# A change to a kernel

A Trainium2 kernel in raw Bass. Each change is traced through the code before it is run; then its result is given, and at the end why.

## The inputs

The reference program's inputs, by name, type and shape:

~~~text
x: float32 [64, 128, 384]
adj: float32 [64, 128, 128]
L0_gnn_W_left: float32 [2, 384, 384]
L0_gnn_W_right: float32 [2, 384, 384]
L0_gnn_W_lin: float32 [2, 384, 384]
L0_gnn_b_lin: float32 [2, 384]
L0_gnn_ln_a: float32 [2, 384]
L0_gnn_ln_b: float32 [2, 384]
L1_gnn_Wq: float32 [384, 384]
L1_gnn_Wk: float32 [384, 384]
L1_gnn_Wv: float32 [384, 384]
L1_gnn_bv: float32 [384]
L1_gnn_Wo: float32 [384, 384]
L1_gnn_bo: float32 [384]
~~~

## The kernel

This version passes the check below. Parts that the changes do not touch are left out, as marked.

~~~python
from contextlib import ExitStack
import concourse.bass as bass
from concourse import mybir
from concourse.alu_op_type import AluOpType as ALU
ACT = mybir.ActivationFunctionType
F32 = mybir.dt.float32
F16 = mybir.dt.float16
AX = mybir.AxisListType.X
P = 128
BU = 2
COLS = BU * P
HEADS = 12
GROUPS = 4
# ... lines 14 to 19 left out
class Unit:
    def __init__(self, n, half, parity):
        self.n, self.half, self.parity = n, half, parity
    @property
    def first(self):
        return isinstance(self.n, int) and self.n == 0
def even(k):
# ... lines 27 to 32 stand in the diff
    def at(self, unit, name, back=0):
        return (unit.n - back) * len(self.names) + self.names.index(name) + 1
class Banks:
    def __init__(self, first, uses, by_act, by_dve, filled, act_took, dve_took):
        self.first, self.uses = first, uses
        self.filled = Steps(filled, uses)
        self.act_took = Steps(act_took, [u for u in uses if by_act(u)])
        self.dve_took = Steps(dve_took, [u for u in uses if by_dve(u)])
    def bank(self, use):
        return self.first + self.uses.index(use) % 4
    def before(self, use):
        k = self.uses.index(use)
        if k >= 4:
            return self.uses[k - 4], 0
        return [other for j, other in enumerate(self.uses) if j % 4 == k][-1], 1
def graph_net_kernel(nc, x, adj, weights, rows, cols, out):
    N, S, H = x.shape
    assert S == P and H % P == 0
    HC = H // P
    D = H // HEADS
    UNITS = N // BU
    LOOPS = (UNITS - 2) // 2
    assert UNITS == 2 * LOOPS + 2 and HC * GROUPS == HEADS and D * GROUPS == P
# ... lines 56 to 60 left out
    out_u = out.rearrange("(u b) s h -> u s b h", b=BU)
    with ExitStack() as ctx:
        def sb(name, shape, dt=F32):
            return ctx.enter_context(nc.sbuf_tensor(name, shape, dt))
        def sem(name):
            return ctx.enter_context(nc.semaphore(name))
# ... lines 67 to 85 left out
        lin = sb("lin", [P, BU, H + 1])
# ... lines 87 to 103 left out
        x1 = sb("x1", [P, BU, H])
# ... lines 105 to 110 left out
        probs = sb("probs", [P, BU, HEADS, P])
# ... lines 112 to 118 left out
        prob_scale = sb("prob_scale", [P, BU, HEADS])
# ... lines 120 to 127 left out
        result = sb("result", [P, BU, H])
        x_loaded = [sem(f"x_loaded{p}") for p in range(2)]
        adj_loaded = [sem(f"adj_loaded{p}") for p in range(2)]
        weight_loaded = [sem(f"weight_loaded{k}") for k in range(3)]
        rows_loaded = sem("rows_loaded")
        weight_hi_ready = sem("weight_hi_ready")
        weight_ready = sem("weight_ready")
        const_set = sem("const_set")
        consts_ready = sem("consts_ready")
        rows_ready = sem("rows_ready")
        l0 = Banks(
            0,
            ["xT0", "xT1"]
            + [s for l in range(2) for s in (
                [f"m{l}_0", f"m{l}_1", f"m{l}_2", f"lin{l}_0", f"u{l}", f"lin{l}_1", f"ctx{l}_0", f"ctx{l}_1"]
                + (["hT0", "hT1"] if l == 0 else []))],
            lambda u: u[0] in "xmhc",
            lambda u: u[0] in "xmluc",
            sem("l0_filled"), sem("l0_act_took"), sem("l0_dve_took"))
        masks_ready = Steps(sem("masks_ready"), ["masks"])
        scores_ready = Steps(sem("scores_ready"), ["layer0", "layer1"])
        exp_ready = Steps(sem("exp_ready"), ["layer0", "layer1"])
        att_ready = Steps(sem("att_ready"), ["layer0", "layer1"])
        var_ready = Steps(sem("var_ready"), ["layer0", "layer1", "x1"])
        root_ready = Steps(sem("root_ready"), ["layer0", "layer1", "x1"])
        coef_ready = Steps(sem("coef_ready"), ["layer0", "layer1", "x1"])
        hT_ready = Steps(sem("hT_ready"), ["hi", "lo"])
        affine_step = Steps(sem("affine_step"), ["scaled", "shifted"])
        x1_ready = Steps(sem("x1_ready"), ["x1"])
        l0_own = Steps(sem("l0_own"), [f"{s}{l}" for l in range(2) for s in ("stats", "spread", "scale")]
                       + ["y", "ystats", "ymoments"])
        l1 = Banks(
            4,
            ["xT0", "xT1", "qk0", "qk1", "qk2"] + [f"s{b}_{g}" for b in range(BU) for g in range(GROUPS)]
            + ["v0", "v1"] + [f"pT{b}_{c}" for b in range(BU) for c in range(HC)] + ["oT0", "oT1", "y0", "y1"],
            lambda u: u[0] in "xqpo",
            lambda u: u[0] in "xqsvoy",
            sem("l1_filled"), sem("l1_act_took"), sem("l1_dve_took"))
        residual_ready = Steps(sem("residual_ready"), ["residual"])
# ... lines 167 to 173 stand in the diff
        result_ready = Steps(sem("result_ready"), ["result"])
        result_stored = sem("result_stored")
        l1_own = Steps(sem("l1_own"), ["nonzero0", "live0", "nonzero1", "live1", "inverse0", "inverse1",
                                       "stats2", "moments2"])
        def loads(unit):
            return 16 * unit.half + 16
        def bank0(use, a=0, b=512):
            return psum[:, l0.bank(use), a:b]
        def bank1(use, a=0, b=512):
            return psum[:, l1.bank(use), a:b]
        block = ctx.enter_context(nc.Block())
        @block.sync
        def _(sp):
            def load_x(p, n):
# ... lines 188 to 201 stand in the diff
                if w >= 3:
                    sp.wait_ge(weight_ready, w - 2)
                sp.dma_start(stage[:, w % 3, :], weights[:, w]).then_inc(weight_loaded[w % 3], 16)
                if w == 1:
                    sp.dma_start(row[:, :, :], rows.partition_broadcast(P)).then_inc(rows_loaded, 16)
                    sp.dma_start(ln_col[:, :, :], cols).then_inc(rows_loaded, 16)
# ... lines 208 to 220 stand in the diff
            def bank_free(banks, unit, use):
                old, back = banks.before(use)
                if back and unit.first:
                    return
                if old in banks.act_took.names:
                    pe.wait_ge(banks.act_took.sem, banks.act_took.at(unit, old, back))
                if old in banks.dve_took.names:
                    pe.wait_ge(banks.dve_took.sem, banks.dve_took.at(unit, old, back))
            def split_product(o, lhs, rhs, terms):
                last = None
                for t in range(terms):
                    for n, (lh, rh) in enumerate(((0, 0), (0, 1), (1, 0))):
                        last = pe.matmul(o, lhs(lh, t), rhs(rh, t), start=(t == 0 and n == 0),
# ... lines 234 to 248 left out
            def l0_xT(u):
                pe.wait_ge(x_loaded[u.parity], loads(u))
                pe.wait_ge(adj_loaded[u.parity], loads(u))
                transpose_rows(l0, u, ("xT0", "xT1"), x_nat[:, u.parity], adj_nat[:, u.parity])
            def l0_m(u, l, c):
                if c == 0 and l == 0:
                    pe.wait_ge(l0.act_took.sem, l0.act_took.at(u, "xT1"))
                    pe.wait_ge(l0.dve_took.sem, l0.dve_took.at(u, "xT1"))
# ... lines 257 to 265 left out
            def l0_lin(u, l, b):
                use = f"lin{l}_{b}"
                bank_free(l0, u, use)
                split_product(bank0(use, 0, H), lambda h, t: hT_half[h][:, t, b * P:(b + 1) * P],
                              lambda h, t: w_half[h][:, LIN[l], t, :], HC).then_inc(l0.filled.sem, 1)
            def l0_u(u, l):
                use = f"u{l}"
                pe.wait_ge(l0.act_took.sem, l0.act_took.at(u, f"m{l}_2"))
                pe.wait_ge(l0.dve_took.sem, l0.dve_took.at(u, f"m{l}_2"))
# ... lines 275 to 281 left out
                last.then_inc(l0.filled.sem, 1)
            def l0_ctx(u, l):
                pe.wait_ge(att_ready.sem, att_ready.at(u, f"layer{l}"))
                pe.wait_ge(l0.dve_took.sem, l0.dve_took.at(u, f"lin{l}_1"))
                for b in range(BU):
                    use = f"ctx{l}_{b}"
                    bank_free(l0, u, use)
                    pe.matmul(bank0(use, 0, H + 1), attT[:, b, :], lin[:, b, :], start=True,
                              stop=True).then_inc(l0.filled.sem, 1)
            def l0_hT(u):
                pe.wait_ge(l0.act_took.sem, l0.act_took.at(u, "ctx0_1"))
                pe.wait_ge(l0.dve_took.sem, l0.dve_took.at(u, "ctx0_1"))
                transpose_rows(l0, u, ("hT0", "hT1"), z)
            def l1_xT(u):
                pe.wait_ge(x1_ready.sem, x1_ready.at(u, "x1"))
                transpose_rows(l1, u, ("xT0", "xT1"), x1)
            def l1_qk(u, c):
                if c == 0:
                    pe.wait_ge(l1.act_took.sem, l1.act_took.at(u, "xT1"))
                    pe.wait_ge(l1.dve_took.sem, l1.dve_took.at(u, "xT1"))
# ... lines 302 to 307 left out
                last.then_inc(l1.filled.sem, 1)
            def l1_s(u, b):
                if b == 0:
                    pe.wait_ge(l1.act_took.sem, l1.act_took.at(u, "qk2"))
                    pe.wait_ge(l1.dve_took.sem, l1.dve_took.at(u, "qk2"))
                for g0 in (0, 2):
                    for g in (g0, g0 + 1):
                        bank_free(l1, u, f"s{b}_{g}")
                    for c in range(HC):
                        for n, (lh, rh) in enumerate(((0, 0), (0, 1), (1, 0))):
                            for g in (g0, g0 + 1):
# ... lines 319 to 324 left out
                                if c == HC - 1 and n == 2:
                                    mm.then_inc(l1.filled.sem, 1)
            def l1_v(u, b):
                use = f"v{b}"
                bank_free(l1, u, use)
# ... lines 330 to 336 stand in the diff
                    for k in range(4):
                        last = pe.transpose(bank1(use, k * P, (k + 1) * P), probs[:, b, 4 * c + k, :], ident[:, :])
                    last.then_inc(l1.filled.sem, 1)
            def l1_oT(u, b):
                use = f"oT{b}"
                pe.wait_ge(l1.act_took.sem, l1.act_took.at(u, f"pT{b}_{HC - 1}"))
                if b == 0:
                    pe.wait_ge(l1.dve_took.sem, l1.dve_took.at(u, "v1"))
# ... lines 345 to 351 left out
                last.then_inc(l1.filled.sem, 1)
            def l1_y(u, b):
                use = f"y{b}"
                pe.wait_ge(l1.act_took.sem, l1.act_took.at(u, f"oT{b}"))
                pe.wait_ge(l1.dve_took.sem, l1.dve_took.at(u, f"oT{b}"))
# ... lines 357 to 392 stand in the diff
            for l in range(2):
                pe.wait_ge(weight_ready, LIN[l])
                for c in range(HC):
                    l0_m(a, l, c)
                pe.wait_ge(weight_ready, LIN[l] + 1)
                l0_lin(a, l, 0)
                l0_u(a, l)
                l0_lin(a, l, 1)
# ... lines 401 to 411 stand in the diff
                l1_qk(b, c)
            l1_s(b, 0)
# ... lines 414 to 425 stand in the diff
                return t[:, 2 * k:2 * k + n, :].rearrange("p c n -> p (c n)")
            def weight_high(w):
# ... lines 428 to 430 left out
            def l0_xT(u):
                act.wait_ge(l0.filled.sem, l0.filled.at(u, "xT0"))
                act.activation(flat(hT_hi, 0, 2), bank0("xT0"), ACT.Copy).then_inc(l0.act_took.sem, 1)
                act.wait_ge(l0.filled.sem, l0.filled.at(u, "xT1"))
                act.activation(flat(hT_hi, 1, 1), bank0("xT1", 0, COLS), ACT.Copy)
                act.activation(adjT[:, :, :].rearrange("p b n -> p (b n)"), bank0("xT1", COLS), ACT.Copy)\
                   .then_inc(l0.act_took.sem, 1)
            def l0_m(u, l, c):
                act.wait_ge(l0.filled.sem, l0.filled.at(u, f"m{l}_{c}"))
                act.activation(m_hi[:, c].rearrange("p s n -> p (s n)"), bank0(f"m{l}_{c}"), ACT.Copy)\
                   .then_inc(l0.act_took.sem, 1)
            def l0_exp(u, l):
                act.wait_ge(scores_ready.sem, scores_ready.at(u, f"layer{l}"))
                act.activation(expT[:, :, :], scoreT[:, :, :], ACT.Exp, scale=1.0 / (W_SCALE * TEMPER))\
                   .then_inc(exp_ready.sem, 1)
            def l0_norm(u, l):
                act.wait_ge(coef_ready.sem, coef_ready.at(u, f"layer{l}"))
                for b in range(BU):
                    act.activation(z[:, b, :], bank0(f"ctx{l}_{b}", 0, H), ACT.Identity,
                                   bias=ln_shift[:, b:b + 1], scale=ln_scale[:, b:b + 1])\
                       .then_inc(l0.act_took.sem, 1)
            def l0_hT(u):
                for k, use in enumerate(("hT0", "hT1")):
                    act.wait_ge(l0.filled.sem, l0.filled.at(u, use))
                    for c in range(2 * k, min(2 * k + 2, HC)):
                        last = act.activation(h_T[:, c, :], bank0(use, c % 2 * COLS, (c % 2 + 1) * COLS), ACT.Relu,
                                              bias=ln_col[:, 1, c:c + 1], scale=ln_col[:, 0, c:c + 1])
                    last.then_inc(l0.act_took.sem, 1)
            def l0_x1(u):
                act.wait_ge(coef_ready.sem, coef_ready.at(u, "x1"))
                for b in range(BU):
                    last = act.activation(x1[:, b, :], y[:, b, :], ACT.Identity,
                                          bias=ln_shift[:, b:b + 1], scale=ln_scale[:, b:b + 1])
                last.then_inc(x1_ready.sem, 1)
            def l1_xT(u):
                for k, use in enumerate(("xT0", "xT1")):
                    n = 2 - k
                    act.wait_ge(l1.filled.sem, l1.filled.at(u, use))
                    act.activation(flat(xT_hi, k, n), bank1(use, 0, n * COLS), ACT.Copy).then_inc(l1.act_took.sem, 1)
            def l1_qk(u, c):
                act.wait_ge(l1.filled.sem, l1.filled.at(u, f"qk{c}"))
                act.activation(qk_hi[:, c].rearrange("p s n -> p (s n)"), bank1(f"qk{c}"), ACT.Copy)\
                   .then_inc(l1.act_took.sem, 1)
# ... lines 474 to 483 stand in the diff
                    act.wait_ge(l1.filled.sem, l1.filled.at(u, f"pT{b}_{c}"))
                    act.activation(probsT[:, b, 4 * c:4 * c + 4, :].rearrange("p k n -> p (k n)"),
                                   bank1(f"pT{b}_{c}"), ACT.Copy).then_inc(l1.act_took.sem, 1)
            def l1_oT(u, b):
                act.wait_ge(l1.filled.sem, l1.filled.at(u, f"oT{b}"))
                act.activation(oT_hi[:, b].rearrange("p c n -> p (c n)"), bank1(f"oT{b}", 0, H), ACT.Copy)\
                   .then_inc(l1.act_took.sem, 1)
            def l1_result(u):
                act.wait_ge(coef2_ready.sem, coef2_ready.at(u, "y2"))
                if not u.first:
                    act.wait_ge(result_stored, 16 * u.n)
                for b in range(BU):
# ... lines 496 to 528 stand in the diff
            a = even(0)
            l0_xT(a)
            for c in range(HC):
                l0_m(a, 0, c)
# ... lines 533 to 535 left out
            l0_norm(a, 0)
            l0_hT(a)
            for c in range(HC):
                l0_m(a, 1, c)
# ... lines 540 to 563 stand in the diff
                return t[:, 2 * k:2 * k + n, :].rearrange("p c n -> p (c n)")
            def weight_low(w):
                dve.wait_ge(weight_hi_ready, w + 1)
                dve.scalar_tensor_tensor(out=w_lo[:, w].rearrange("p c n -> p (c n)"), in0=stage[:, w % 3, :],
                                         scalar=W_SCALE, in1=w_hi[:, w].rearrange("p c n -> p (c n)"),
                                         op0=ALU.mult, op1=ALU.subtract).then_inc(weight_ready, 1)
            def low_half(banks, unit, use, lo, hi, n):
                dve.wait_ge(banks.act_took.sem, banks.act_took.at(unit, use))
                dve.tensor_tensor(lo, psum[:, banks.bank(use), 0:n], hi, ALU.subtract)\
                   .then_inc(banks.dve_took.sem, 1)
            def l0_xT(u):
                for k, use in enumerate(("xT0", "xT1")):
                    low_half(l0, u, use, flat(hT_lo, k, 2 - k), flat(hT_hi, k, 2 - k), (2 - k) * COLS)
            def l0_m(u, l, c):
                low_half(l0, u, f"m{l}_{c}", m_lo[:, c].rearrange("p s n -> p (s n)"),
                         m_hi[:, c].rearrange("p s n -> p (s n)"), 2 * COLS)
            def l0_lin(u, l, b):
                dve.wait_ge(l0.filled.sem, l0.filled.at(u, f"lin{l}_{b}"))
                dve.tensor_tensor(lin[:, b, 0:H], bank0(f"lin{l}_{b}", 0, H), row[:, B_LIN[l], :], ALU.add)\
                   .then_inc(l0.dve_took.sem, 1)
            def l0_scores(u, l):
# ... lines 585 to 593 left out
            def l0_att(u, l):
                dve.wait_ge(exp_ready.sem, exp_ready.at(u, f"layer{l}"))
                dve.tensor_tensor(attT[:, :, :], expT[:, :, :], adjT[:, :, :], ALU.mult).then_inc(att_ready.sem, 1)
            def l0_stats(u, l):
# ... lines 598 to 611 left out
            def l0_coef(u, l):
# ... lines 613 to 621 left out
            def l0_hT(u):
                dve.wait_ge(l0.act_took.sem, l0.act_took.at(u, "hT1"))
                dve.tensor_copy(hT_hi[:, :, :], h_T[:, :, :]).then_inc(hT_ready.sem, 1)
                dve.wait_ge(hT_ready.sem, hT_ready.at(u, "hi"))
                dve.tensor_tensor(hT_lo[:, :, :], h_T[:, :, :], hT_hi[:, :, :], ALU.subtract)\
                   .then_inc(hT_ready.sem, 1)
            def l0_y(u):
# ... lines 629 to 639 left out
            def l0_y_coef(u):
                dve.wait_ge(root_ready.sem, root_ready.at(u, "x1"))
                dve.tensor_copy(ln_scale[:, :], root[:, :])
                dve.scalar_tensor_tensor(out=ln_shift[:, :], in0=moments[:, :, 0], scalar=-1.0, in1=root[:, :],
                                         op0=ALU.mult, op1=ALU.mult).then_inc(coef_ready.sem, 1)
# ... lines 645 to 647 left out
            def l1_qk(u, c):
                low_half(l1, u, f"qk{c}", qk_lo[:, c].rearrange("p s n -> p (s n)"),
                         qk_hi[:, c].rearrange("p s n -> p (s n)"), 2 * COLS)
            def l1_scores(u, b):
                if b == 0:
                    dve.wait_ge(adj_loaded[u.parity], loads(u))
                bias = adj_nat[:, u.parity, b, :].unsqueeze(1).to_broadcast([P, HC, P])
                for g in range(GROUPS):
                    use = f"s{b}_{g}"
                    dve.wait_ge(l1.filled.sem, l1.filled.at(u, use))
                    dve.scalar_tensor_tensor(out=probs[:, b, g * HC:(g + 1) * HC, :],
# ... lines 659 to 664 stand in the diff
                dve.tensor_reduce(minimum[:, b, :], probs[:, b, :, :], AX, ALU.min)\
                   .then_inc(extrema_ready.sem, 1)
                dve.wait_ge(extrema_ready.sem, extrema_ready.at(u, f"graph{b}"))
# ... lines 668 to 673 left out
            def l1_prob_scale(u, b):
                dve.wait_ge(probs_ready.sem, probs_ready.at(u, f"graph{b}"))
                dve.reciprocal(inverse_sum[:, b, :], prob_sum[:, b, :]).then_inc(l1_own.sem, 1)
                dve.wait_ge(l1_own.sem, l1_own.at(u, f"inverse{b}"))
                dve.scalar_tensor_tensor(out=prob_scale[:, b, :], in0=live[:, b, :], scalar=1.0 / W_SCALE,
                                         in1=inverse_sum[:, b, :], op0=ALU.mult, op1=ALU.mult)\
                   .then_inc(prob_scale_ready.sem, 1)
            def l1_v(u, b):
                dve.wait_ge(l1.filled.sem, l1.filled.at(u, f"v{b}"))
                dve.tensor_tensor(v[:, b, :], bank1(f"v{b}", 0, H), row[:, BV, :], ALU.add)\
                   .then_inc(l1.dve_took.sem, 1)
            def l1_oT(u, b):
                low_half(l1, u, f"oT{b}", oT_lo[:, b].rearrange("p c n -> p (c n)"),
                         oT_hi[:, b].rearrange("p c n -> p (c n)"), H)
            def l1_y(u, b):
                if b == 0:
                    dve.wait_ge(residual_ready.sem, residual_ready.at(u, "residual"))
                dve.wait_ge(l1.filled.sem, l1.filled.at(u, f"y{b}"))
                dve.scalar_tensor_tensor(out=y2[:, b, :], in0=bank1(f"y{b}", 0, H), scalar=1.0 / W_SCALE,
                                         in1=residual[:, b, :], op0=ALU.mult, op1=ALU.add)\
                   .then_inc(l1.dve_took.sem, 1)
            def l1_stats(u):
                dve.wait_ge(l1.dve_took.sem, l1.dve_took.at(u, "y1"))
# ... lines 697 to 702 left out
                   .then_inc(var2_ready.sem, 1)
            def l1_coef(u):
# ... lines 705 to 751 stand in the diff
            dve.wait_ge(rows_loaded, 32)
            for r in (*B_LIN, BV):
                last = dve.tensor_scalar(row[:, r, :], row[:, r, :], W_SCALE, None, ALU.mult)
# ... lines 755 to 757 left out
            l0_xT(a)
            for c in range(HC):
                l0_m(a, 0, c)
            for w in range(3, 6):
# ... lines 762 to 767 stand in the diff
                        weight_low(w)
                l0_lin(a, l, 0)
                l0_scores(a, l)
# ... lines 771 to 786 stand in the diff
            for g in range(BU):
                l1_scores(b, g)
                l1_extrema(b, g)
            l1_v(b, 0)
# ... lines 791 to 802 stand in the diff
                pool.wait_ge(l0.act_took.sem, l0.act_took.at(u, "xT1"))
                pool.tensor_tensor(side_mask[:, :, 0, :], adjT[:, :, :],
                                   tri_left[:, :].unsqueeze(1).to_broadcast([P, BU, P]), ALU.mult)
                pool.tensor_tensor(side_mask[:, :, 1, :], adj_nat[:, u.parity, :, :],
                                   tri_right[:, :].unsqueeze(1).to_broadcast([P, BU, P]), ALU.mult)\
                    .then_inc(masks_ready.sem, 1)
            def l0_root(u, l):
                pool.wait_ge(var_ready.sem, var_ready.at(u, f"layer{l}"))
                pool.tensor_tensor(root[:, :], moments[:, :, 1], half_power[:, :], ALU.pow)\
                    .then_inc(root_ready.sem, 1)
            def l0_affine(u):
                pool.wait_ge(l0.act_took.sem, l0.act_took.at(u, "ctx1_1"))
                pool.tensor_tensor(scaled[:, :, :], z[:, :, :],
                                   row[:, LN_A1:LN_A1 + 1, :].to_broadcast([P, BU, H]), ALU.mult)\
                    .then_inc(affine_step.sem, 1)
                pool.wait_ge(affine_step.sem, affine_step.at(u, "scaled"))
                pool.tensor_tensor(shifted[:, :, :], scaled[:, :, :],
                                   row[:, LN_B1:LN_B1 + 1, :].to_broadcast([P, BU, H]), ALU.add)\
                    .then_inc(affine_step.sem, 1)
            def l0_y_root(u):
                pool.wait_ge(var_ready.sem, var_ready.at(u, "x1"))
                pool.tensor_tensor(root[:, :], spread[:, :], minus_half_power[:, :], ALU.pow)\
                    .then_inc(root_ready.sem, 1)
            def l1_residual(u):
                pool.wait_ge(x1_ready.sem, x1_ready.at(u, "x1"))
                if not u.first:
                    pool.wait_ge(l1.dve_took.sem, l1.dve_took.at(u, "y1", back=1))
                pool.tensor_tensor(residual[:, :, :], x1[:, :, :],
                                   row[:, BO:BO + 1, :].to_broadcast([P, BU, H]), ALU.add)\
                    .then_inc(residual_ready.sem, 1)
            def l1_scale_probs(u, b):
# ... lines 834 to 854 stand in the diff
            pool.memset(half_power[:, :], 0.5)
            pool.memset(minus_half_power[:, :], -0.5).then_inc(const_set, 1)
# ... lines 857 to 864 left out
            a = even(0)
            pool.wait_ge(rows_ready, 1)
            pool.wait_ge(adj_loaded[a.parity], loads(a))
# ... lines 868 to 883 stand in the diff
    import numpy as np
# ... lines 885 to 888 left out
    H = x.shape[-1]
    HC = H // 128
# ... lines 891 to 906 left out
~~~

## The check

Each version is built for the chip and then run in the instruction-level simulator with its race detector on. The run must end, and the outputs must be finite and agree with the reference within bounds. A version can fail by a data race, a semaphore race, a deadlock, NaN or inf, wrong values, a read of memory that it has not written, or a refusal by the build. The simulator fills memory that was never written with NaN and refuses most reads of bytes that still belong to an earlier tile.

## Change 1, to the kernel above

~~~diff
--- before.py
+++ after.py
@@ -27,6 +27,8 @@
     return Unit(2 * k, k, 0)
 def odd(k):
     return Unit(2 * k + 1, k, 1)
+def following(unit):
+    return even(unit.half + 1) if unit.parity else odd(unit.half)
 class Steps:
     def __init__(self, sem, names):
         self.sem, self.names = sem, names
@@ -167,7 +169,7 @@
         extrema_ready = Steps(sem("extrema_ready"), ["graph0", "graph1"])
         probs_ready = Steps(sem("probs_ready"), ["graph0", "graph1"])
         prob_scale_ready = Steps(sem("prob_scale_ready"), ["graph0", "graph1"])
-        probs_scaled = Steps(sem("probs_scaled"), ["graph0", "graph1"])
+        probs_scaled = [Steps(sem(f"probs_scaled{b}"), [f"graph{b}"]) for b in range(BU)]
         var2_ready = Steps(sem("var2_ready"), ["y2"])
         root2_ready = Steps(sem("root2_ready"), ["y2"])
         coef2_ready = Steps(sem("coef2_ready"), ["y2"])
@@ -188,14 +190,16 @@
                 sp.dma_start(x_nat[:, p, :, :], x_u[n]).then_inc(x_loaded[p], 16)
             def load_adj(p, n):
                 sp.dma_start(adj_nat[:, p, :, :], adj_u[n]).then_inc(adj_loaded[p], 16)
-            def phase(a, b, load):
-                if load:
-                    sp.wait_ge(coef_ready.sem, coef_ready.at(b, "x1"))
-                    load_x(1 - a.parity, a.n + 1)
-                    sp.wait_ge(l1.dve_took.sem, l1.dve_took.at(b, "s1_3"))
-                    load_adj(1 - a.parity, a.n + 1)
-                sp.wait_ge(result_ready.sem, result_ready.at(b, "result"))
-                sp.dma_start(out_u[b.n], result[:, :, :]).then_inc(result_stored, 16)
+            def store(c):
+                sp.wait_ge(result_ready.sem, result_ready.at(c, "result"))
+                sp.dma_start(out_u[c.n], result[:, :, :]).then_inc(result_stored, 16)
+            def phase(a, b, c):
+                sp.wait_ge(coef_ready.sem, coef_ready.at(b, "x1"))
+                load_x(1 - a.parity, a.n + 1)
+                if c is not None:
+                    store(c)
+                sp.wait_ge(l1.dve_took.sem, l1.dve_took.at(b, "s1_3"))
+                load_adj(1 - a.parity, a.n + 1)
             load_x(0, 0)
             load_adj(0, 0)
             for w in range(MATS):
@@ -208,13 +212,13 @@
                 if w == 2:
                     load_x(1, 1)
                     load_adj(1, 1)
-            phase(odd(0), even(0), True)
+            phase(odd(0), even(0), None)
             with sp.Fori(0, LOOPS - 1) as i:
-                phase(even(i + 1), odd(i), True)
-                phase(odd(i + 1), even(i + 1), True)
-            phase(even(LOOPS), odd(LOOPS - 1), True)
-            phase(odd(LOOPS), even(LOOPS), False)
-            phase(None, odd(LOOPS), False)
+                phase(even(i + 1), odd(i), even(i))
+                phase(odd(i + 1), even(i + 1), odd(i))
+            phase(even(LOOPS), odd(LOOPS - 1), even(LOOPS - 1))
+            for c in (odd(LOOPS - 1), even(LOOPS), odd(LOOPS)):
+                store(c)
             sp.wait_ge(result_stored, 16 * UNITS)
         @block.tensor
         def _(pe):
@@ -330,7 +334,7 @@
                 split_product(bank1(use, 0, H), lambda h, t: xT_half[h][:, t, b * P:(b + 1) * P],
                               lambda h, t: w_half[h][:, WV, t, :], HC).then_inc(l1.filled.sem, 1)
             def l1_pT(u, b):
-                pe.wait_ge(probs_scaled.sem, probs_scaled.at(u, f"graph{b}"))
+                pe.wait_ge(probs_scaled[b].sem, probs_scaled[b].at(u, f"graph{b}"))
                 for c in range(HC):
                     use = f"pT{b}_{c}"
                     bank_free(l1, u, use)
@@ -357,36 +361,49 @@
                 bank_free(l1, u, use)
                 split_product(bank1(use, 0, H), lambda h, t: oT_half[h][:, b, t, :],
                               lambda h, t: w_half[h][:, WO, t, :], HC).then_inc(l1.filled.sem, 1)
-            def phase(a, b):
-                l0_xT(a)
+            def phase(a, b, c, more=True):
                 l0_m(a, 0, 0)
+                if c is not None:
+                    l1_pT(c, 0)
                 l0_m(a, 0, 1)
+                if c is not None:
+                    l1_pT(c, 1)
+                l0_m(a, 0, 2)
+                if c is not None:
+                    l1_oT(c, 0)
+                    l1_oT(c, 1)
+                l0_lin(a, 0, 0)
+                if c is not None:
+                    l1_y(c, 0)
+                    l1_y(c, 1)
                 l1_xT(b)
-                l0_m(a, 0, 2)
+                l0_u(a, 0)
                 l1_qk(b, 0)
-                l0_lin(a, 0, 0)
-                l1_qk(b, 1)
-                l0_u(a, 0)
-                l1_qk(b, 2)
                 l0_lin(a, 0, 1)
                 l0_ctx(a, 0)
+                l1_qk(b, 1)
+                l1_qk(b, 2)
+                l0_hT(a)
                 l1_s(b, 0)
+                l0_m(a, 1, 0)
                 l1_s(b, 1)
-                l0_hT(a)
+                l0_m(a, 1, 1)
+                l0_m(a, 1, 2)
                 l1_v(b, 0)
-                l1_v(b, 1)
-                for c in range(HC):
-                    l0_m(a, 1, c)
                 l0_lin(a, 1, 0)
                 l0_u(a, 1)
                 l0_lin(a, 1, 1)
-                l1_pT(b, 0)
+                l1_v(b, 1)
                 l0_ctx(a, 1)
-                l1_pT(b, 1)
-                l1_oT(b, 0)
-                l1_oT(b, 1)
-                l1_y(b, 0)
-                l1_y(b, 1)
+                if more:
+                    l0_xT(following(a))
+            def l1_end(c):
+                l1_pT(c, 0)
+                l1_pT(c, 1)
+                l1_oT(c, 0)
+                l1_oT(c, 1)
+                l1_y(c, 0)
+                l1_y(c, 1)
             pe.wait_ge(consts_ready, 1)
             a = even(0)
             l0_xT(a)
@@ -401,11 +418,15 @@
                 l0_ctx(a, l)
                 if l == 0:
                     l0_hT(a)
+            l0_xT(odd(0))
             pe.wait_ge(weight_ready, MATS)
-            phase(odd(0), even(0))
-            with pe.Fori(0, LOOPS) as i:
-                phase(even(i + 1), odd(i))
-                phase(odd(i + 1), even(i + 1))
+            phase(odd(0), even(0), None)
+            with pe.Fori(0, LOOPS - 1) as i:
+                phase(even(i + 1), odd(i), even(i))
+                phase(odd(i + 1), even(i + 1), odd(i))
+            phase(even(LOOPS), odd(LOOPS - 1), even(LOOPS - 1))
+            phase(odd(LOOPS), even(LOOPS), odd(LOOPS - 1), more=False)
+            l1_end(even(LOOPS))
             b = odd(LOOPS)
             l1_xT(b)
             for c in range(HC):
@@ -414,12 +435,7 @@
             l1_s(b, 1)
             l1_v(b, 0)
             l1_v(b, 1)
-            l1_pT(b, 0)
-            l1_pT(b, 1)
-            l1_oT(b, 0)
-            l1_oT(b, 1)
-            l1_y(b, 0)
-            l1_y(b, 1)
+            l1_end(b)
         @block.scalar
         def _(act):
             def flat(t, k, n):
@@ -474,10 +490,10 @@
             def l1_exp(u, b, part):
                 if part == 0:
                     act.wait_ge(extrema_ready.sem, extrema_ready.at(u, f"graph{b}"))
-                for k in range(6 * part, 6 * part + 6):
+                for k in range(3 * part, 3 * part + 3):
                     last = act.activation(probs[:, b, k, :], probs[:, b, k, :], ACT.Exp,
                                           bias=minus_max[:, b, k:k + 1], accum_out=prob_sum[:, b, k:k + 1])
-                if part == 1:
+                if part == 3:
                     last.then_inc(probs_ready.sem, 1)
             def l1_pT(u, b):
                 for c in range(HC):
@@ -496,33 +512,48 @@
                     last = act.activation(result[:, b, :], y2[:, b, :], ACT.Identity,
                                           bias=ln_shift2[:, b:b + 1], scale=root2[:, b:b + 1])
                 last.then_inc(result_ready.sem, 1)
-            def phase(a, b):
-                l0_xT(a)
+            def phase(a, b, c, more=True):
                 l0_m(a, 0, 0)
+                l0_norm(b, 1)
+                if c is not None:
+                    l1_pT(c, 0)
                 l0_m(a, 0, 1)
+                if c is not None:
+                    l1_pT(c, 1)
+                l0_m(a, 0, 2)
+                if c is not None:
+                    l1_oT(c, 0)
+                    l1_oT(c, 1)
+                l0_x1(b)
                 l1_xT(b)
-                l0_m(a, 0, 2)
+                l0_exp(a, 0)
                 l1_qk(b, 0)
+                if c is not None:
+                    l1_result(c)
                 l1_qk(b, 1)
-                l0_exp(a, 0)
+                l0_norm(a, 0)
                 l1_qk(b, 2)
-                l0_norm(a, 0)
                 l0_hT(a)
+                l0_m(a, 1, 0)
                 l1_exp(b, 0, 0)
-                l0_m(a, 1, 0)
+                l0_m(a, 1, 1)
                 l1_exp(b, 0, 1)
-                l0_m(a, 1, 1)
+                l1_exp(b, 0, 2)
+                l0_m(a, 1, 2)
+                l1_exp(b, 0, 3)
                 l1_exp(b, 1, 0)
-                l0_m(a, 1, 2)
                 l1_exp(b, 1, 1)
                 l0_exp(a, 1)
-                l1_pT(b, 0)
-                l0_norm(a, 1)
-                l1_pT(b, 1)
-                l1_oT(b, 0)
-                l1_oT(b, 1)
-                l0_x1(a)
-                l1_result(b)
+                l1_exp(b, 1, 2)
+                l1_exp(b, 1, 3)
+                if more:
+                    l0_xT(following(a))
+            def l1_end(c):
+                l1_pT(c, 0)
+                l1_pT(c, 1)
+                l1_oT(c, 0)
+                l1_oT(c, 1)
+                l1_result(c)
             for w in range(3):
                 weight_high(w)
             act.wait_ge(rows_loaded, 32)
@@ -540,24 +571,24 @@
             for w in range(6, MATS):
                 weight_high(w)
             l0_exp(a, 1)
-            l0_norm(a, 1)
-            l0_x1(a)
-            phase(odd(0), even(0))
-            with act.Fori(0, LOOPS) as i:
-                phase(even(i + 1), odd(i))
-                phase(odd(i + 1), even(i + 1))
+            l0_xT(odd(0))
+            phase(odd(0), even(0), None)
+            with act.Fori(0, LOOPS - 1) as i:
+                phase(even(i + 1), odd(i), even(i))
+                phase(odd(i + 1), even(i + 1), odd(i))
+            phase(even(LOOPS), odd(LOOPS - 1), even(LOOPS - 1))
+            phase(odd(LOOPS), even(LOOPS), odd(LOOPS - 1), more=False)
             b = odd(LOOPS)
+            l0_norm(b, 1)
+            l1_end(even(LOOPS))
+            l0_x1(b)
             l1_xT(b)
             for c in range(HC):
                 l1_qk(b, c)
             for g in range(BU):
-                l1_exp(b, g, 0)
-                l1_exp(b, g, 1)
-            l1_pT(b, 0)
-            l1_pT(b, 1)
-            l1_oT(b, 0)
-            l1_oT(b, 1)
-            l1_result(b)
+                for part in range(4):
+                    l1_exp(b, g, part)
+            l1_end(b)
         @block.vector
         def _(dve):
             def flat(t, k, n):
@@ -659,6 +690,11 @@
                                              in0=bank1(use, 0, H).rearrange("p (c n) -> p c n", c=HC),
                                              scalar=SCALE / (W_SCALE * W_SCALE), in1=bias,
                                              op0=ALU.mult, op1=ALU.add).then_inc(l1.dve_took.sem, 1)
+            def l1_scale_probs(u, b):
+                dve.wait_ge(prob_scale_ready.sem, prob_scale_ready.at(u, f"graph{b}"))
+                dve.tensor_tensor(probs[:, b, :, :], probs[:, b, :, :],
+                                  prob_scale[:, b, :].unsqueeze(2).to_broadcast([P, HEADS, P]), ALU.mult)\
+                   .then_inc(probs_scaled[b].sem, 1)
             def l1_extrema(u, b):
                 dve.wait_ge(l1.dve_took.sem, l1.dve_took.at(u, f"s{b}_3"))
                 dve.tensor_reduce(minus_max[:, b, :], probs[:, b, :, :], AX, ALU.max, negate=True)
@@ -705,47 +741,59 @@
                 dve.wait_ge(root2_ready.sem, root2_ready.at(u, "y2"))
                 dve.scalar_tensor_tensor(out=ln_shift2[:, :], in0=moments2[:, :, 0], scalar=-1.0, in1=root2[:, :],
                                          op0=ALU.mult, op1=ALU.mult).then_inc(coef2_ready.sem, 1)
-            def phase(a, b):
-                l0_xT(a)
+            def phase(a, b, c, more=True):
+                l0_coef(b, 1)
                 l0_m(a, 0, 0)
                 l0_m(a, 0, 1)
+                l0_m(a, 0, 2)
+                if c is not None:
+                    l1_oT(c, 0)
+                    l1_oT(c, 1)
+                l0_y(b)
+                l0_lin(a, 0, 0)
+                l0_y_coef(b)
+                if c is not None:
+                    l1_y(c, 0)
+                    l1_y(c, 1)
+                    l1_stats(c)
                 l1_xT(b)
-                l0_m(a, 0, 2)
+                l0_scores(a, 0)
+                if c is not None:
+                    l1_coef(c)
+                l0_att(a, 0)
                 l1_qk(b, 0)
-                l0_lin(a, 0, 0)
-                l1_qk(b, 1)
-                l0_scores(a, 0)
-                l1_qk(b, 2)
-                l0_att(a, 0)
                 l0_lin(a, 0, 1)
                 l0_stats(a, 0)
+                l1_qk(b, 1)
+                l0_coef(a, 0)
+                l1_qk(b, 2)
+                l0_hT(a)
                 l1_scores(b, 0)
-                l0_coef(a, 0)
+                l0_m(a, 1, 0)
                 l1_extrema(b, 0)
                 l1_scores(b, 1)
-                l0_hT(a)
-                l1_v(b, 0)
-                l1_v(b, 1)
-                l0_m(a, 1, 0)
-                l1_extrema(b, 1)
                 l0_m(a, 1, 1)
                 l0_m(a, 1, 2)
+                l1_extrema(b, 1)
+                l1_v(b, 0)
+                l0_lin(a, 1, 0)
                 l1_prob_scale(b, 0)
-                l0_lin(a, 1, 0)
                 l0_scores(a, 1)
                 l0_lin(a, 1, 1)
+                l0_att(a, 1)
+                l1_v(b, 1)
+                l0_stats(a, 1)
+                if more:
+                    l0_xT(following(a))
                 l1_prob_scale(b, 1)
-                l0_att(a, 1)
-                l0_stats(a, 1)
-                l0_coef(a, 1)
-                l1_oT(b, 0)
-                l1_oT(b, 1)
-                l1_y(b, 0)
-                l0_y(a)
-                l1_y(b, 1)
-                l0_y_coef(a)
-                l1_stats(b)
-                l1_coef(b)
+                l1_scale_probs(b, 1)
+            def l1_end(c):
+                l1_oT(c, 0)
+                l1_oT(c, 1)
+                l1_y(c, 0)
+                l1_y(c, 1)
+                l1_stats(c)
+                l1_coef(c)
             dve.memset(lin[:, :, H:H + 1], W_SCALE)
             for w in range(3):
                 weight_low(w)
@@ -762,6 +810,8 @@
                 weight_low(w)
             for l in range(2):
                 if l == 1:
+                    l0_coef(a, 0)
+                    l0_hT(a)
                     for c in range(HC):
                         l0_m(a, 1, c)
                     for w in range(6, MATS):
@@ -771,16 +821,18 @@
                 l0_lin(a, l, 1)
                 l0_att(a, l)
                 l0_stats(a, l)
-                l0_coef(a, l)
-                if l == 0:
-                    l0_hT(a)
-            l0_y(a)
-            l0_y_coef(a)
-            phase(odd(0), even(0))
-            with dve.Fori(0, LOOPS) as i:
-                phase(even(i + 1), odd(i))
-                phase(odd(i + 1), even(i + 1))
+            l0_xT(odd(0))
+            phase(odd(0), even(0), None)
+            with dve.Fori(0, LOOPS - 1) as i:
+                phase(even(i + 1), odd(i), even(i))
+                phase(odd(i + 1), even(i + 1), odd(i))
+            phase(even(LOOPS), odd(LOOPS - 1), even(LOOPS - 1))
+            phase(odd(LOOPS), even(LOOPS), odd(LOOPS - 1), more=False)
             b = odd(LOOPS)
+            l0_coef(b, 1)
+            l1_end(even(LOOPS))
+            l0_y(b)
+            l0_y_coef(b)
             l1_xT(b)
             for c in range(HC):
                 l1_qk(b, c)
@@ -791,12 +843,8 @@
             l1_v(b, 1)
             l1_prob_scale(b, 0)
             l1_prob_scale(b, 1)
-            l1_oT(b, 0)
-            l1_oT(b, 1)
-            l1_y(b, 0)
-            l1_y(b, 1)
-            l1_stats(b)
-            l1_coef(b)
+            l1_scale_probs(b, 1)
+            l1_end(b)
         @block.gpsimd
         def _(pool):
             def l0_masks(u):
@@ -834,21 +882,21 @@
                 pool.wait_ge(prob_scale_ready.sem, prob_scale_ready.at(u, f"graph{b}"))
                 pool.tensor_tensor(probs[:, b, :, :], probs[:, b, :, :],
                                    prob_scale[:, b, :].unsqueeze(2).to_broadcast([P, HEADS, P]), ALU.mult)\
-                    .then_inc(probs_scaled.sem, 1)
+                    .then_inc(probs_scaled[b].sem, 1)
             def l1_root(u):
                 pool.wait_ge(var2_ready.sem, var2_ready.at(u, "y2"))
                 pool.tensor_tensor(root2[:, :], variance2[:, :], minus_half_power[:, :], ALU.pow)\
                     .then_inc(root2_ready.sem, 1)
-            def phase(a, b):
+            def phase(a, b, c):
+                l0_affine(b)
+                l0_y_root(b)
                 l0_masks(a)
+                if c is not None:
+                    l1_root(c)
                 l1_residual(b)
                 l0_root(a, 0)
                 l1_scale_probs(b, 0)
-                l1_scale_probs(b, 1)
                 l0_root(a, 1)
-                l0_affine(a)
-                l0_y_root(a)
-                l1_root(b)
             pool.memset(ident[:, :], 0.0)
             pool.memset(tri_left[:, :], 1.0)
             pool.memset(tri_right[:, :], 1.0)
@@ -868,16 +916,19 @@
             l0_masks(a)
             l0_root(a, 0)
             l0_root(a, 1)
-            l0_affine(a)
-            l0_y_root(a)
-            phase(odd(0), even(0))
-            with pool.Fori(0, LOOPS) as i:
-                phase(even(i + 1), odd(i))
-                phase(odd(i + 1), even(i + 1))
+            pool.wait_ge(adj_loaded[1], 16)
+            phase(odd(0), even(0), None)
+            with pool.Fori(0, LOOPS - 1) as i:
+                phase(even(i + 1), odd(i), even(i))
+                phase(odd(i + 1), even(i + 1), odd(i))
+            phase(even(LOOPS), odd(LOOPS - 1), even(LOOPS - 1))
+            phase(odd(LOOPS), even(LOOPS), odd(LOOPS - 1))
             b = odd(LOOPS)
+            l0_affine(b)
+            l1_root(even(LOOPS))
+            l0_y_root(b)
             l1_residual(b)
             l1_scale_probs(b, 0)
-            l1_scale_probs(b, 1)
             l1_root(b)
 def kernel(x, adj, L0_gnn_W_left, L0_gnn_W_right, L0_gnn_W_lin, L0_gnn_b_lin, L0_gnn_ln_a, L0_gnn_ln_b,
            L1_gnn_Wq, L1_gnn_Wk, L1_gnn_Wv, L1_gnn_bv, L1_gnn_Wo, L1_gnn_bo):
~~~

### Trace

1. The hunks in order.
   - `following(unit)` gives the next unit.
   - `probs_scaled` becomes two semaphores, one per graph.
   - Sync: `store(c)` moves one phase later; loops run `LOOPS - 1` trips.
   - PE `l1_pT` waits on `probs_scaled[b]`.
   - PE `phase(a, b, c, more)`: units a, b and c overlap, and `l0_xT(following(a))` closes the phase. The prologue adds `l0_xT(odd(0))`. PSUM banks 0 to 7 are involved.
   - ACT: `l1_exp` has four parts of three heads. `l0_norm(b, 1)`, `l0_x1(b)` and `l1_result(c)` move to later phases; `l0_xT(odd(0))` is added to the prologue.
   - DVE: `l1_scale_probs` is new and handles graph 1. `l0_coef(b, 1)`, `l0_y(b)` and `l0_y_coef(b)` move into the next phase; `l0_xT` moves to the previous one.
   - Pool: scales graph 0 only; affine and roots move; a wait on `adj_loaded[1]` is added.
   - The list of uses in `l0 = Banks(...)`, and so the step numbering, is not altered.

2. Helper and bounds. `following(even(k))` has parity 0 and gives `odd(k)`; `following(odd(k))` gives `even(k + 1)`. With phases odd(0), then even(i+1) and odd(i+1) for i in 0..LOOPS-2, then even(LOOPS) and odd(LOOPS) with `more=False`, the transposed units run 1, 2, ..., 2*LOOPS+1. UNITS is 2*LOOPS+2, so the last is right. This closes.

3. Split of `probs_scaled`. Graph 0 is incremented by Pool alone and graph 1 by DVE alone, once per unit each. `Steps(..., [f"graph{b}"])` makes `at` equal n + 1, and PE waits with the same name. With one shared semaphore two engines could have met one wait; the split prevents that. The DVE operands are `probs` and a broadcast `prob_scale`, both SBUF, with the same start partition. `prob_scale` is covered by the wait on `prob_scale_ready`. This closes.

4. `l1_exp`. `range(3 * part, 3 * part + 3)` for parts 0 to 3 covers heads 0 to 11, and `part == 3` signals once. Phase and tail both call all four parts, in order. This closes.

5. Order of fills in the l0 banks. The names are, by index: xT0 0, xT1 1, m0_0 2, m0_1 3, m0_2 4, lin0_0 5, u0 6, lin0_1 7, ctx0_0 8, ctx0_1 9, hT0 10, hT1 11, m1_0 12, m1_1 13, m1_2 14, lin1_0 15, u1 16, lin1_1 17, ctx1_0 18, ctx1_1 19. There are 20. The new PE phase runs m0, lin0_0, u0, lin0_1, ctx0, hT, m1, lin1_0, u1, lin1_1, ctx1, then xT of the next unit. That is the numbered order, so `l0.filled` keeps its meaning.

6. Does the ACT order match `act_took` as well? The predicate `u[0] in "xmhc"` keeps xT0, xT1, m0_0, m0_1, m0_2, ctx0_0, ctx0_1, hT0, hT1, m1_0, m1_1, m1_2, ctx1_0, ctx1_1: 14 names. `at` is `(unit.n - back) * len(self.names) + self.names.index(name) + 1`. For unit 0, ctx1_0 is 13 and ctx1_1 is 14. For unit 1, xT0 is 15 and xT1 is 16.

7. ACT prologue by hand. `l0_xT(a)` adds 2 (total 2), three `l0_m` add 3 (5), `l0_norm(a, 0)` adds 2 (7), `l0_hT(a)` adds 2 (9), three `l0_m(a, 1, c)` add 3 (12). `l0_exp(a, 1)` increments `exp_ready` only. Formerly `l0_norm(a, 1)` then brought 14. Now `l0_norm(a, 1)` is gone and `l0_xT(odd(0))` follows, also bringing 14. So unit 1's transposes produce values 13 and 14, which the numbering gives to ctx1_0 and ctx1_1 of unit 0. Lines 533 to 535 are left out; they stand between the first `l0_m` loop and `l0_norm(a, 0)`. They precede the change, and the old total of exactly 14 per unit fits them adding nothing.

8. Can ACT reach `l0_xT(odd(0))`? It waits for `l0.filled` at 20 + 1 = 21 and 22. PE fills 20 in its prologue and then runs `l0_xT(odd(0))`. Its waits are `x_loaded[1]` and `adj_loaded[1]` at 16, from `load_x(1, 1)` and `load_adj(1, 1)`. xT0 and xT1 reuse the banks of u1 and lin1_1, which belong to `dve_took` and are consumed by DVE before that. Nothing printed blocks this, so ACT reaches 14.

9. What do the consumers of xT then wait for? DVE calls `l0_xT(odd(0))`, whose `low_half` has `dve.wait_ge(banks.act_took.sem, banks.act_took.at(unit, use))`, that is 15 for xT0. The count is 14. PE goes to `phase(odd(0), even(0), None)`, first `l0_m(a, 0, 0)`: `pe.wait_ge(l0.act_took.sem, l0.act_took.at(u, "xT1"))`, that is 16.

10. Can ACT still raise the count? Its next call in `phase` is `l0_m(a, 0, 0)`, which waits for `l0.filled.at(u, "m0_0")` = 20 + 3 = 23. Fill 23 is PE's m0_0 of unit 1, which stands behind PE's wait for 16. The two missing increments are those of `l0_norm(b, 1)`, which stands after `l0_m(a, 0, 0)` in ACT's order. The printed increments of this semaphore are all in the ACT block. So PE waits for ACT at 16 with the count 14, and ACT waits for PE at 23 with the count 22. DVE also stands at 15, before `l0_coef(b, 1)`, so `coef_ready` for layer1, which `l0_norm(b, 1)` needs, does not come either.

11. Is a race met before the stop? Pool's `l0_affine(b)` waits for `at(u, "ctx1_1")` = 14, which the transposes of unit 1 meet too early, so it could read `z` before the layer-1 norm writes it. The only writes of `z` made by then are those of `l0_norm(a, 0)`, counts 6 and 7, ordered before 14. The conflicting layer-1 write is never issued. PE's reuse of ctx1_0's bank (m0_0, index 2 against 18, both bank 2) would likewise get a false release at 13, but `l0_m` stops first at 16. Both faults stay hidden behind the stop.

12. Early `adjT` write. ACT rewrites `adjT` in `l0_xT(odd(0))` after filled 22; PE issues that fill after `l0_ctx(a, 1)` waited on `att_ready` layer1, so DVE's multiply by `adjT` has finished. `hT_hi` is last read by lin1_1, whose fill is counted before 21. The Trainium skill's TensorE page says matmuls complete in program order, so that order holds. No race there.

13. Sync. It waits for `coef_ready` of even(0) at "x1" before loading unit 2, and DVE never reaches it. This is a consequence, not a separate cause.

14. Weighing. The certain fault is the out-of-order consumption count on `l0.act_took`: at the first phase ACT holds 14, DVE wants 15 and PE wants 16, while ACT waits for PE's fill 23. This occurs on every schedule. The false releases of `z` and of ctx1's bank are possible races that lie behind it. The forecast is a deadlock at the start of the first phase.

Verdict before the run: it deadlocks (chance of passing: 2 in 100).

### Result

The version deadlocked.

~~~text
DeadlockException: Deadlock detected!
simulate(): machine quiescent with 26 timeline(s) still parked — deadlock:
  core 0 I-3820: parked on SemWait { wait: SyncWait { sync_type: semaphore, id: 113, ant_name: Some("l0_filled"), wait_mode: sem_ge_imm, wait_value: Some(23), wait_reg: None }, receive_overhead_ns: 8 }
  core 0 I-4595: parked on SemWait { wait: SyncWait { sync_type: semaphore, id: 114, ant_name: Some("l0_act_took"), wait_mode: sem_ge_imm, wait_value: Some(15), wait_reg: None }, receive_overhead_ns: 7 }
[cut]
~~~

## Trying a fix

Steps 7 to 10 found it: id 114 is DVE's wait for 15, id 113 ACT's for 23. A separate z_ready counts the late ctx1 takes. l0_norm(b, 1) must also precede ACT's m0_0, whose PE fill reuses ctx1_0's bank 2 (step 11).

~~~diff
--- before.py
+++ after.py
@@ -144,7 +144,8 @@
                 [f"m{l}_0", f"m{l}_1", f"m{l}_2", f"lin{l}_0", f"u{l}", f"lin{l}_1", f"ctx{l}_0", f"ctx{l}_1"]
                 + (["hT0", "hT1"] if l == 0 else []))],
-            lambda u: u[0] in "xmhc",
+            lambda u: u[0] in "xmhc" and not u.startswith("ctx1"),
             lambda u: u[0] in "xmluc",
             sem("l0_filled"), sem("l0_act_took"), sem("l0_dve_took"))
+        z_ready = Steps(sem("z_ready"), ["ctx1_0", "ctx1_1"])
         masks_ready = Steps(sem("masks_ready"), ["masks"])
         scores_ready = Steps(sem("scores_ready"), ["layer0", "layer1"])
@@ -227,4 +228,6 @@
                 if back and unit.first:
                     return
+                if old in z_ready.names:
+                    pe.wait_ge(z_ready.sem, z_ready.at(unit, old, back))
                 if old in banks.act_took.names:
                     pe.wait_ge(banks.act_took.sem, banks.act_took.at(unit, old, back))
@@ -465,5 +468,5 @@
                     act.activation(z[:, b, :], bank0(f"ctx{l}_{b}", 0, H), ACT.Identity,
                                    bias=ln_shift[:, b:b + 1], scale=ln_scale[:, b:b + 1])\
-                       .then_inc(l0.act_took.sem, 1)
+                       .then_inc((l0.act_took if l == 0 else z_ready).sem, 1)
             def l0_hT(u):
                 for k, use in enumerate(("hT0", "hT1")):
@@ -514,6 +517,6 @@
                 last.then_inc(result_ready.sem, 1)
             def phase(a, b, c, more=True):
+                l0_norm(b, 1)
                 l0_m(a, 0, 0)
-                l0_norm(b, 1)
                 if c is not None:
                     l1_pT(c, 0)
@@ -860,5 +863,5 @@
                     .then_inc(root_ready.sem, 1)
             def l0_affine(u):
-                pool.wait_ge(l0.act_took.sem, l0.act_took.at(u, "ctx1_1"))
+                pool.wait_ge(z_ready.sem, z_ready.at(u, "ctx1_1"))
                 pool.tensor_tensor(scaled[:, :, :], z[:, :, :],
                                    row[:, LN_A1:LN_A1 + 1, :].to_broadcast([P, BU, H]), ALU.mult)\
~~~

The remaining 12 names of act_took follow ACT's order: unit 1's xT gives 13 and 14, as DVE and PE then expect. z_ready gives affine and the bank reuse their true release. The swap lets ACT free banks 2 and 3 before waiting for m0_0. The remaining orders of fills and takes trace through to the tail. The risk is a left-out wait that names ctx1 in act_took, or a race that the stop hid. Chance of passing: 83 in 100.

The patched version passed the check.

The run confirms that the six edits together pass, and nothing was run on a chip. They cure the fault: each count again follows ACT's order, and the bank of `ctx1_0` is released before `m0_0` is needed. The swap gives up ACT taking `m0_0` ahead of `l0_norm(b, 1)`; moving `m0_0` to a bank that no `ctx1` use holds is another place to mend. That the swap was needed rests on a left-out `bank_free` call in `l0_m`, and no run tested it alone.

## Why change 1 failed

The rule is in `Steps.at`: a value taken from a list of names is right only while the engine increments in the order of that list, and `act_took` takes its list from `uses`. Before the change ACT's prologue and phases ran `l0_norm(a, 1)` before the next unit's `l0_xT`, so the two orders agreed.

The second rule is that a bank's reader must not stand, in its engine's order, behind a wait for the bank's next fill. By `before`, `m0_0` takes over the bank of `ctx1_0`. The change put ACT's `l0_norm(b, 1)` behind its wait for `m0_0`, so correct numbering alone would likely leave a cycle; the `bank_free` call in `l0_m` is left out, and this was not run. Earlier the norm of the previous unit came before that wait.

The code settles that a chip would hang too: no instruction that is reached supplies the counts.

The trace in hindsight. The forecast of a deadlock was right, by the real cause. Steps 7, 9 and 10 decided it. The two printed waits, DVE's for 15 and ACT's for 23, match steps 9 and 10; PE's wait for 16 is not in the printed part of the message.

Step 7 leaned on left-out lines beside `l0_norm(a, 0)`; the parked wait for 15 agrees with its total of 14. Of step 11's early releases, that of the bank of `ctx1_0` is not reached, and that of `z`, by the code, is reached at 14 but meets no layer-1 write before the stop; the patched version has neither, since `l0_affine` and `bank_free` use `z_ready` for the `ctx1` takes. The trace named the shared bank 2 but did not see that correct numbering alone would likely leave a cycle over it.

To carry over. When a change moves one counted step past another, as here a consumer past the next unit's first consumer, recount every semaphore whose values are taken from a fixed list of names, in each engine's new order. Check too that the bank's next user is not needed before the moved reader.
